# A change to a kernel

A Trainium2 kernel in raw Bass. Each change is traced through the code before it is run; then its result is given, and at the end why.

## The inputs

From the reference program:

~~~python
kernel_name = 'mk_cond_seq_d2_seqx_r4_9a159a'
~~~

The reference program's inputs, by name, type and shape:

~~~text
x: float32 [64, 64, 256]
cond_1024: float32 [64, 256]
mask_BxS_bf0: bool [64, 64]
L0_cond_Wqkv: float32 [256, 768]
L0_cond_Wproj: float32 [256, 256]
L0_cond_bproj: float32 [256]
L0_cond_W1: float32 [256, 1024]
L0_cond_b1: float32 [1024]
L0_cond_W2: float32 [1024, 256]
L0_cond_b2: float32 [256]
L0_cond_g1: float32 [256]
L0_cond_be1: float32 [256]
L0_cond_g2: float32 [256]
L0_cond_be2: float32 [256]
L0_cond_Wada: float32 [256, 1536]
L0_cond_bada: float32 [1536]
L1_cond_w_adaln1: float32 [512, 256]
L1_cond_b_adaln1: float32 [512]
L1_cond_w_adaln2: float32 [512, 256]
L1_cond_b_adaln2: float32 [512]
L1_cond_wq: float32 [256, 256]
L1_cond_bq: float32 [256]
L1_cond_wk: float32 [256, 256]
L1_cond_bk: float32 [256]
L1_cond_wv: float32 [256, 256]
L1_cond_bv: float32 [256]
L1_cond_wo: float32 [256, 256]
L1_cond_bo: float32 [256]
L1_cond_w1: float32 [1024, 256]
L1_cond_b1: float32 [1024]
L1_cond_w2: float32 [256, 1024]
L1_cond_b2: float32 [256]
~~~

## The kernel

This version passes the check below. Parts that the changes do not touch are left out, as marked.

~~~python
from contextlib import ExitStack
import numpy as np
import concourse.bass as bass
from concourse import mybir
F32 = mybir.dt.float32
F32R = mybir.dt.float32r
BF16 = mybir.dt.bfloat16
U8 = mybir.dt.uint8
ALU = mybir.AluOpType
ACT = mybir.ActivationFunctionType
AX = mybir.AxisListType
P = 128
NSEQ, S, D = 64, 64, 256
H, HD = 16, 16
MLP = 1024
BS = 8
NB = NSEQ // BS
BT = BS * S
NT = BT // P
KT = D // P
MC = MLP // P
PAIRS = P // (2 * HD)
PP = H // 4
VW = 2 * HD
PARTS = (range(0, NT - 1), range(NT - 1, NT))
# ... lines 26 to 28 left out
COLS = {}
# ... lines 30 to 36 left out
class Step:
    def __init__(self, n):
        def at(i):
            return (i, i // NB, i % NB) if 0 <= i < 2 * NB else None
        self.attn, self.mlp, self.nxt = at(n), at(n - 1), at(n + 1)
# ... lines 42 to 44 left out
def wait(eng, sem, value):
    if isinstance(value, int) and value <= 0:
        return
    eng.wait_ge(sem, value)
def build(nc, a, out):
    with ExitStack() as ctx:
        def sb(name, shape, dt=F32):
            return ctx.enter_context(nc.sbuf_tensor(name, shape, dt))
        def sem(name):
            return ctx.enter_context(nc.semaphore(name))
        def sems(name):
            return [sem(f"{name}_l0"), sem(f"{name}_l1")]
        ident = sb("ident", [P, P])
# ... lines 58 to 79 left out
        xm = [sb(f"xm_{part}", [P, KT, BT], F32R) for part in ("hi", "lo")]
        gate_bias = sb("gate_bias", [P, 2, D])
        gate_a = sb("gate_a", [P, NT, D])
        stats_a_buf = sb("stats_a", [P, NT, 6])
        mv_a = sb("mv_a", [P, NT, 2])
        ve_a = sb("ve_a", [P, NT])
        rstd_a = sb("rstd_a", [P, NT])
        qsel = sb("qsel", [P, KT, BS, 2, S])
        kpar = sb("kpar", [P, KT, 2, BT])
        vals = sb("vals", [P, BS, PP, 2, VW])
# ... lines 90 to 99 stand in the diff
        pad_bf = sb("pad_bf", [P, BT], BF16)
        table_tmp = pad_bf[:, 0:2 * KT * NSEQ].bitcast(F32).rearrange("p (k n) -> p k n", k=KT)
        gate_m = sb("gate_m", [P, NT, D])
        stats_m = sb("stats_m", [P, NT, 6])
        mv_m = sb("mv_m", [P, NT, 2])
# ... lines 105 to 108 left out
        hid = [sb(f"hid_{part}", [P, MC, BT], F32R) for part in ("hi", "lo")]
        hid_full = sb("hid_full", [P, MC // 2, BT])
        gated_m = sb("gated_m", [P, 2, D])
        tmp_mod = sb("tmp_mod", [P, 2, BT])
        parts, at = [], 0
        for cols_k in (6 * D, 3 * D, MLP):
            parts.append(early[:, at:at + KT * cols_k].rearrange("p (k n) -> p k n", k=KT))
            at += KT * cols_k
        wada, stage_wqkv0, stage_w1_0 = parts
        stage_wqkv = [stage_wqkv0, stage[:, 0:KT * 3 * D].rearrange("p (k n) -> p k n", k=KT)]
        stage_w1 = [stage_w1_0, stage[:, :].rearrange("p (k n) -> p k n", k=KT)]
        stage_w2 = stage[:, :].rearrange("p (c d) -> p c d", c=MC)
        wad1 = probsT[:, :, :].rearrange("p k n -> p (k n)").rearrange("p (k n) -> p k n", k=KT)
        wad2 = x_attn[0][:, :, :].rearrange("p t d -> p (t d)").rearrange("p (k n) -> p k n", k=KT)
        bada_gates, gates = gated_a[0:NSEQ, :, :], gated_m[0:NSEQ, :, :]
# ... lines 124 to 130 stand in the diff
        mid_dram = nc.dram_tensor("between_layers", [NB * BT, D], F32, kind="Internal").ap()
        gate_dram = nc.dram_tensor("gate_table", [2, NSEQ, D], F32, kind="Internal").ap()
        ident_loaded, const_loaded, cond_loaded, cols_loaded = sem("ident_loaded"), sem("const_loaded"), sem("cond_loaded"), sem("cols_loaded")
        bada_loaded = sem("bada_loaded")
        rows_loaded, wada_a_loaded, wada_loaded, wad1_loaded = sem("rows_loaded"), sem("wada_a_loaded"), sem("wada_loaded"), sem("wad1_loaded")
        wqkv_loaded, wproj_loaded, w1_loaded, w2_loaded = sems("wqkv_loaded"), sems("wproj_loaded"), sems("w1_loaded"), sems("w2_loaded")
        zeroed, setup_dve, setup_exp = sem("zeroed"), sem("setup_dve"), sem("setup_exp")
        bk_ready, pool_const = sem("bk_ready"), sem("pool_const")
        silu_ready, mods_done, gates_done, fold_done = sem("silu_ready"), sem("mods_done"), sem("gates_done"), sem("fold_done")
        tables_ready, gates_ready = sem("tables_ready"), sem("gates_ready")
        gates_stored, x_stored = sem("gates_stored"), sem("x_stored")
        x_loaded = [sem(f"x_loaded{i}") for i in range(2)]
        gate_a_loaded, gate_m_loaded = sem("gate_a_loaded"), sem("gate_m_loaded")
        pad_loaded, pad_ready = sem("pad_loaded"), sem("pad_ready")
        stats_done_a, var_done_a, rstd_done_a, xn_done_a = sem("stats_done_a"), sem("var_done_a"), sem("rstd_done_a"), sem("xn_done_a")
        aggr_done_a = sem("aggr_done_a")
        xnT_done_a, mod_mul_a, mod_add_a = sem("xnT_done_a"), sem("mod_mul_a"), sem("mod_add_a")
        hi_done_a, lo_done_a, hi_done_m, lo_done_m = sem("hi_done_a"), sem("lo_done_a"), sem("hi_done_m"), sem("lo_done_m")
        wqkv_hi, wqkv_lo, w1_hi, w1_lo = sems("wqkv_hi"), sems("wqkv_lo"), sems("w1_hi"), sems("w1_lo")
        w2_hi, w2_lo = sems("w2_hi"), sems("w2_lo")
        hid_hi_done, hid_lo_done = sem("hid_hi_done"), sem("hid_lo_done")
        qk_done, v_done = sem("qk_done"), sem("v_done")
        q_act, k_act, k_dve = sem("q_by_act"), sem("k_by_act"), sem("k_by_dve")
        v_act, v_dve = sem("v_by_act"), sem("v_by_dve")
# ... lines 155 to 162 stand in the diff
        proj_gated = sem("proj_gated")
        bias_a, bias_m = sem("gated_bias_a"), sem("gated_bias_m")
        stats_done_m, aggr_done_m, var_done_m, rstd_done_m, xn_done_m = sem("stats_done_m"), sem("aggr_done_m"), sem("var_done_m"), sem("rstd_done_m"), sem("xn_done_m")
        xnT_done_m, mod_mul_m, mod_add_m = sem("xnT_done_m"), sem("mod_mul_m"), sem("mod_add_m")
        up_done, gelu_done, down_done = sem("up_done"), sem("gelu_done"), sem("down_done")
        res_m_ready, mlp_out = sem("res_m_ready"), sem("mlp_out")
        down_gated = sem("down_gated")
        def proj_read(n, tiles):
            return (proj_gated if n < NB else attn_out, NT * n + tiles)
        def up_bank(c):
            return bank_o[c - 2] if c in (2, 3) else bank_l[c % 2]
        def probs_of(n, x):
            return probs[:, (BS * n + x) % 6, :]
# ... lines 176 to 181 left out
        def col(name, k=0):
            at = COLS[name][0] + k
# ... lines 184 to 188 left out
        def _(sp):
# ... lines 190 to 227 left out
            def step(st):
                if st.attn:
                    n, l, b = st.attn
                if st.mlp:
                    m, lm, bm = st.mlp
                if not st.attn:
                    for t in range(NT):
                        sp.wait_ge(mlp_out, NT * m + t + 1)
                        sp.dma_start(out_v[bm][:, t, :], x_attn[m % 2][:, t, :]).then_inc(x_stored, 16)
                    return
                if st.nxt and n > 0:
                    sp.wait_ge(attn_out, NT * n)
                    load_x(n + 1)
                if l == 1 and b < NB - 1:
                    sp.wait_ge(pad_ready, b + 1)
                    load_pad((b + 1) * BT)
                if n == 2:
                    sp.wait_ge(w2_lo[0], MC)
                    load_stage(stage_wqkv[1], "wqkv1", wqkv_loaded[1])
                if n == NB - 1:
                    sp.wait_ge(wqkv_lo[1], KT)
                    load_stage(stage_w1[1], "w1_1", w1_loaded[1])
                if l == 0 and b < NB - 1:
                    sp.wait_ge(attn_out, NT * (n + 1))
                    load_gate(0, gate_a, b + 1, gate_a_loaded)
                if st.mlp and lm == 0 and bm < NB - 1:
                    sp.wait_ge(down_gated, NT * (m + 1))
                    load_gate(1, gate_m, bm + 1, gate_m_loaded)
                if st.mlp:
                    sp.wait_ge(mlp_out, NT * (m + 1))
                    sp.dma_start((mid_v if lm == 0 else out_v)[bm], x_attn[m % 2][:, :, :]).then_inc(x_stored, 16)
                if n == NB:
                    sp.wait_ge(w1_lo[1], KT)
                    sp.dma_start(stage_w2[:, :, :], a["w2_1"].rearrange("(k p) n -> p k n", p=P)).then_inc(w2_loaded[1], 16)
            schedule(step)
            sp.wait_ge(x_stored, 16 * (2 * NB - 1 + NT))
        @block.tensor
        def _(pe):
            seen = set()
            def first_use(sem_, value=16):
                if sem_.name not in seen:
                    seen.add(sem_.name)
                    pe.wait_ge(sem_, value)
            def norm_transposes(n, xn_done, done, banks, free):
                for part, tiles in enumerate(PARTS):
                    wait(pe, xn_done, NT * n + tiles.stop)
                    for k in range(KT):
                        if part == 0:
                            free(k)
                        for t in tiles:
                            mm = pe.transpose(banks[k][:, t * P:(t + 1) * P], xn[:, t, k * P:(k + 1) * P], ident[:, :])
                        if part == 1:
                            mm.then_inc(done, 1)
            def split_products(out_, lhs, rhs, hi_ready=None, rest_ready=None):
                terms = ((0, 0), (1, 0), (0, 1))
                passes = [(k, w, x) for k in range(KT) for w, x in terms[:2]] + [(k, *terms[2]) for k in range(KT)]
                for i, (k, w, x) in enumerate(passes):
# ... lines 285 to 288 left out
                    mm = pe.matmul(out_, lhs(k, w, x), rhs(k, w, x), start=(i == 0), stop=(i == len(passes) - 1))
# ... lines 290 to 300 left out
            def qkv(n, l, st_mlp):
# ... lines 302 to 304 left out
                for j in range(KT):
                    for c, bank in enumerate((q_bank[j], k_bank[j])):
                        at = c * D + j * P
# ... lines 308 to 317 left out
            def scores(n, l, b, g):
                if g == 0:
                    wait(pe, q_act, 4 * n + 4)
                    wait(pe, k_act, 2 * n + 2)
                    wait(pe, k_dve, 2 * n + 2)
                    if l == 1:
                        wait(pe, pad_ready, b + 1)
                    else:
                        first_use(const_loaded, 32)
                else:
                    wait(pe, shifted, BS * n + 2 * g)
                for u in range(2):
                    r = slice(u * S, (u + 1) * S)
                    if l == 0:
                        dst, mask = bank_s[u][:, :].rearrange("p (x k) -> p x k", k=S), causal[r, :].unsqueeze(1).to_broadcast([S, H // 2, S])
                    else:
                        dst = bank_s[u][:, :].rearrange("p (s x k) -> p s x k", s=2, k=S)
                        mask = pad_bf[r, g * P:(g + 1) * P].rearrange("p (s k) -> p s k", s=2).unsqueeze(2).to_broadcast([S, 2, H // 4, S])
                    pe.matmul(dst, both_halves[r, :], mask, start=True, stop=False)
                for s in (2 * g, 2 * g + 1):
                    for j in range(KT):
                        for u in range(2):
                            r, at, last = slice(u * S, (u + 1) * S), (s % 2 * KT + j) * P, s % 2 == 1 and j == KT - 1
                            mm = pe.matmul(bank_s[u][:, at:at + P].rearrange("p (e k) -> p e k", e=2), qsel[r, j, s, :, :].rearrange("p a q -> p (a q)"),
                                           kpar[r, j, :, s * S:(s + 1) * S], start=False, stop=last)
# ... lines 343 to 349 stand in the diff
                else:
                    wait(pe, probsT_ready, BS * n + x - 1)
# ... lines 352 to 370 stand in the diff
                if t == 0 and n > 0:
                    wait(pe, gelu_done, MC * (n - 1) + 4)
                for s in range(2):
                    for a in range(2):
                        for pp in range(PP):
                            to, at = a * P + s * S, (s * KT + pp // 2) * P + a * S
                            mm = pe.matmul(attn_num[pp * VW:(pp + 1) * VW, to:to + S], vals[:, 2 * t + s, pp, a, :], probsT[:, pp % 2, at:at + S], start=True, stop=True)
# ... lines 378 to 383 stand in the diff
                mm.then_inc(proj_done, 1)
            def up(m, l, c):
                if c == 2:
                    wait(pe, *proj_read(m, NT))
                elif c == 3 and m < 2 * NB - 1:
                    wait(pe, v_act, 8 * (m + 1) + 4)
                    wait(pe, v_dve, 8 * (m + 1) + 4)
                elif c == 3:
                    wait(pe, attnT_ready, NT * (m + 1))
                else:
                    wait(pe, gelu_done, MC * m + {4: 1, 5: 2, 6: 5, 7: 6}[c])
                split_products(up_bank(c)[:, :], lambda k, w, x: w1[w][:, k, c * P:(c + 1) * P], lambda k, w, x: xm[x][:, k, :]).then_inc(up_done, 1)
            def up_first_two(m, l):
# ... lines 397 to 405 left out
                for c in range(2):
                    for k in range(KT):
                        if c == 0:
                            wait(pe, lo_done_m, KT * m + k + 1)
                        mm = pe.matmul(bank_l[c][:, :], w1[0][:, k, c * P:(c + 1) * P], xm[1][:, k, :], start=False, stop=(k == KT - 1))
                    mm.then_inc(up_done, 1)
            def down(m, l, t, first=0, end=MC, alone=False):
                bank = (bank_s if alone else bank_l)[t % 2]
                if first == 0 and t >= 2:
                    wait(pe, *down_read(m, t - 1))
                elif first == 0 and not alone:
                    wait(pe, gelu_done, MC * m + 7 + t)
                for c in range(first, end):
                    if t == 0:
                        wait(pe, hid_lo_done, MC * m + c + 1)
                        first_use(w2_lo[l], MC)
                    for x, w in ((0, 0), (0, 1), (1, 0)):
                        mm = pe.matmul(bank[:, 0:D], hid[x][:, c, t * P:(t + 1) * P], w2[w][:, c, :], start=(c == x == w == 0), stop=(c == MC - 1 and x == 1))
                if end == MC:
                    mm.then_inc(down_done, 1)
# ... lines 426 to 428 left out
            def mods(bank, weights, vec):
                for i, w in enumerate(weights):
                    for j in range(KT):
                        for k in range(KT):
                            o0 = (i * KT + j) * NSEQ
                            mm = pe.matmul(bank[:, o0:o0 + NSEQ], w[:, k, j * P:(j + 1) * P], vec[:, k, :], start=(k == 0), stop=(k == KT - 1))
                mm.then_inc(mods_done, 1)
            def mods_m0_and_gates():
# ... lines 437 to 439 left out
                for g, at in enumerate((2, 5)):
                    for k in range(KT):
                        mm = pe.matmul(bank_o[0][0:NSEQ, g * D:(g + 1) * D], siluT[:, k, :], wada[:, k, at * D:(at + 1) * D], start=(k == 0), stop=(k == KT - 1))
                mm.then_inc(gates_done, 1)
            def mods_l1_and_fold():
# ... lines 445 to 448 left out
                for k in range(KT):
                    mm = pe.matmul(bank_l[0][:, 0:D], bv_wide[:, k, :], wproj[1][:, k, :], start=(k == 0), stop=(k == KT - 1))
# ... lines 451 to 460 left out
            def step(st):
# ... lines 462 to 469 left out
                if st.mlp:
                    m, lm, bm = st.mlp
                if not st.attn:
# ... lines 473 to 478 left out
                    for t in range(NT):
                        down(m, lm, t, alone=True)
                    return
                scores(n, l, b, 0)
                if n == 0:
                    mods_l1_and_fold()
                if st.mlp:
                    up_first_two(m, lm)
                    for c in range(2, MC // 2):
                        up(m, lm, c)
                scores(n, l, b, 1)
# ... lines 490 to 533 stand in the diff
            bv_wide = cols[:, COLS["bv"][0]:COLS["bv"][0] + KT].unsqueeze(2).to_broadcast([P, KT, P])
            pe.wait_ge(cols_loaded, 16)
            schedule(step)
        @block.vector
        def _(dve):
# ... lines 539 to 542 left out
            def variances(n, part, st_, mv, ve, done, aggr, var, read):
# ... lines 544 to 550 left out
                dve.tensor_scalar(ve[:, tiles.start:tiles.stop], mv[:, tiles.start:tiles.stop, 1], EPS, None, ALU.add).then_inc(var, 1)
            def normalise(n, part, x, mv, rstd, rstd_done, done):
                wait(dve, rstd_done, 2 * n + part + 1)
                for t in PARTS[part]:
                    dve.tensor_scalar(xn[:, t, :], x[:, t, :], mv[:, t, 0:1], rstd[:, t:t + 1], ALU.subtract, ALU.mult).then_inc(done, 1)
# ... lines 556 to 576 left out
            def rest(n, hi, lo, tiles=range(KT)):
                for k in tiles:
                    wait(dve, hi, KT * n + k + 1)
                    dve.tensor_tensor(xm[1][:, k, :], tmp_mod[:, k, :], xm[0][:, k, :].bitcast(F32), ALU.subtract).then_inc(lo, 1)
            def tile_stats_a(n, t):
                tile_stats(n, x_in[n % 2], t, (x_loaded[n % 2], 16 * (n // 2 + 1)), stats_a_buf, stats_done_a, aggr_done_a)
            def variances_a(n, part):
                variances(n, part, stats_a_buf, mv_a, ve_a, stats_done_a, aggr_done_a, var_done_a, xn_done_a)
            def stats_a(n):
                for t in range(NT):
                    tile_stats_a(n, t)
                for part in range(2):
                    variances_a(n, part)
            def normalise_a(n, m=-1, parts=(0, 1)):
                wait(dve, xnT_done_m, KT * (m + 1))
                for part in parts:
                    normalise(n, part, x_in[n % 2], mv_a, rstd_a, rstd_done_a, xn_done_a)
            def modulate_a(n, l, b, m=None, soon=False):
                modulate(n, l, b, 0, bank_s, xnT_done_a, mod_mul_a, mod_add_a, None if m is None else (lo_done_m, KT * (m + 1)), soon)
            def tile_stats_m(m, t):
                tile_stats(m, x_attn[m % 2], t, (attn_out, NT * m + t + 1), stats_m, stats_done_m, aggr_done_m)
            def variances_m(m, part):
                variances(m, part, stats_m, mv_m, ve_m, stats_done_m, aggr_done_m, var_done_m, xn_done_m)
# ... lines 600 to 611 left out
            def values(n, t):
                wait(dve, v_done, NT * n + max(t + 1, 2))
                wait(dve, pv_done, NT * n)
# ... lines 615 to 618 left out
            def pad_mask(n, b):
                wait(dve, pad_loaded, 16 * (b + 1))
                wait(dve, scores_done, BS * n)
                dve.tensor_scalar(pad_bf[:, :], pad_u8[:, :], MASKED, None, ALU.mult).then_inc(pad_ready, 1)
            def shift(n, x):
                at, src = (y.rearrange("p (g k) -> p g k", k=S) for y in (probs_of(n, x), bank_s[x % 2][:, :]))
                wait(dve, scores_done, BS * n + x + 1)
                dve.tensor_reduce(row_max[:, x % 2, :], src, AX.X, ALU.max).then_inc(max_done, 1)
                wait(dve, max_done, BS * n + x + 1)
                wait(dve, probsT_done, BS * n + x - 5)
                dve.tensor_tensor(at, src, row_max[:, x % 2, :].unsqueeze(2).to_broadcast([P, H // 2, S]), ALU.subtract).then_inc(shifted, 1)
# ... lines 630 to 648 stand in the diff
                    wait(dve, gate_a_loaded, 32 * (b + 1))
                    dve.tensor_tensor(gated_a[:, t % 2, :], bank_o[0][:, 0:D], gate_a[:, t, :], ALU.mult).then_inc(proj_gated, 1)
                    wait(dve, proj_gated, NT * b + t + 1)
                    src = gated_a[:, t % 2, :]
                else:
                    src = bank_o[0][:, 0:D]
                wait(dve, res_a_ready, NT * n + t + 1)
                wait(dve, x_stored, 16 * (n - 1))
                dve.tensor_tensor(x_attn[n % 2][:, t, :], src, x_in[n % 2][:, t, :], ALU.add).then_inc(attn_out, 1)
            def add_down(m, l, b, t, banks=bank_l):
                wait(dve, down_done, NT * m + t + 1)
                if l == 0:
                    wait(dve, gate_m_loaded, 32 * (b + 1))
                    dve.tensor_tensor(gated_m[:, t % 2, :], banks[t % 2][:, 0:D], gate_m[:, t, :], ALU.mult).then_inc(down_gated, 1)
                    wait(dve, down_gated, NT * b + t + 1)
                    src = gated_m[:, t % 2, :]
                else:
                    src = banks[t % 2][:, 0:D]
                wait(dve, res_m_ready, NT * m + t + 1)
                dve.tensor_tensor(x_attn[m % 2][:, t, :], src, x_attn[m % 2][:, t, :], ALU.add).then_inc(mlp_out, 1)
            dve.wait_ge(setup_exp, 1)
            dve.tensor_scalar(siluT[:, :, :], siluT[:, :, :], 1.0, None, ALU.add).then_inc(setup_dve, 1)
            dve.wait_ge(setup_dve, 1)
            dve.reciprocal(siluT[:, :, :], siluT[:, :, :]).then_inc(setup_dve, 1)
# ... lines 673 to 677 left out
            for i, name in enumerate(("bada_sc_a", "bada_sc_m", "sc1_1", "sc2_1")):
                at = COLS[name][0]
# ... lines 680 to 722 left out
            def step(st):
                m = None
                if st.mlp:
                    m, lm, bm = st.mlp
# ... lines 727 to 739 left out
                if st.mlp:
                    modulate(m, lm, bm, 1, bank_l, xnT_done_m, mod_mul_m, mod_add_m, (lo_done_a, KT * (n + 1)))
                values(n, 0)
                values(n, 1)
                if st.mlp:
                    rest(m, hi_done_m, lo_done_m)
                if n == 0:
                    table_m0_and_gates()
                shift(n, 0)
                shift(n, 1)
                values(n, 2)
# ... lines 751 to 805 stand in the diff
            def queries(n, l, j):
                wait(act, qk_done, 4 * n + 2 * j + 1)
                wait(act, scores_done, BS * n)
                for x, name in enumerate(("pair0", "pair1")):
                    bias = 0.0 if l == 0 else bq_par[:, 2 * j + x:2 * j + x + 1]
                    act.activation(qsel[:, j, :, x, :], q_bank[j][:, :].rearrange("p (s q) -> p s q", q=S), ACT.Identity, bias=bias, scale=col(name)).then_inc(q_act, 1)
# ... lines 812 to 816 left out
            def values(n, t):
                wait(act, v_done, NT * n + max(t + 1, 2))
                wait(act, pv_done, NT * n)
                src = v_at[t][0:S, :].rearrange("p (a b e d) -> p a b e d", a=PP, b=2, e=2)
                for e in range(2):
                    dst = vals[e * S:(e + 1) * S, 2 * t, :, :, e * HD:(e + 1) * HD]
                    act.activation(dst, src[:, :, :, e, :], ACT.Copy).then_inc(v_act, 1)
            def exps(n, s):
                wait(act, shifted, BS * n + s + 1)
                act.activation(probs_of(n, s), probs_of(n, s), ACT.Exp, scale=SCALE).then_inc(probs_ready, 1)
            def read_probsT(n, s):
# ... lines 828 to 837 stand in the diff
            def gelu(m, l, c):
                wait(act, up_done, MC * m + c + 1)
                wait(act, hid_lo_done, MC * m + c - 3)
                act.activation(hid_full[:, c % 4, :], up_bank(c)[:, :], ACT.Gelu, bias=col(f"b1_{l}", c)).then_inc(gelu_done, 1)
            def hidden_hi(m, c):
                if m == c == 0:
                    for done in (wqkv_lo[0], w1_lo[0]):
                        act.wait_ge(done, KT)
                    act.wait_ge(mods_done, 2)
                    act.wait_ge(gates_done, 1)
                wait(act, gelu_done, MC * m + c + 1)
                if c == 0:
                    wait(act, down_done, NT * m)
                act.activation(hid[0][:, c, :], hid_full[:, c % 4, :], ACT.Copy).then_inc(hid_hi_done, 1)
            def modulated_hi(n, add, hi, read=None):
                if read:
                    wait(act, *read)
                for k in range(KT):
                    wait(act, add, KT * n + k + 1)
                    act.activation(xm[0][:, k, :], tmp_mod[:, k, :], ACT.Copy).then_inc(hi, 1)
            def weights_hi(stages, w, loaded, hi):
                act.wait_ge(loaded, 16 * KT)
                for k in range(KT):
                    act.activation(w[0][:, k, :], stages[:, k, :], ACT.Copy).then_inc(hi, 1)
# ... lines 862 to 877 left out
            def step(st):
                if st.mlp:
                    m, lm, bm = st.mlp
# ... lines 881 to 899 left out
                exps(n, 0)
                exps(n, 1)
                if n == 0:
                    w2_rounded(0)
                if n == NB + 1:
                    act.wait_ge(down_done, NT * NB)
                    w2_rounded(1)
                if st.mlp:
                    gelu(m, lm, 0)
                    gelu(m, lm, 1)
# ... lines 910 to 954 stand in the diff
        @block.gpsimd
        def _(pool):
            def rstd(n, part, ve, out_, var, xn_done, done):
                at = slice(PARTS[part].start, PARTS[part].stop)
                wait(pool, var, 2 * n + part + 1)
                wait(pool, xn_done, NT * n)
                pool.tensor_tensor(out_[:, at], ve[:, at], half_neg[:, at], ALU.pow).then_inc(done, 1)
            def rstd_attn(n, part):
                rstd(n, part, ve_a, rstd_a, var_done_a, xn_done_a, rstd_done_a)
            def rstd_mlp(m, part):
                rstd(m, part, ve_m, rstd_m, var_done_m, xn_done_m, rstd_done_m)
            def residual(i, l, b, kind, tiles=range(NT)):
                x, gate, loaded, ready, gated, bias, xn_done = ((x_in[i % 2], gate_a, gate_a_loaded, res_a_ready, bias_a, row(f"bproj_{l}"), xn_done_a) if kind == "a" else
                                                                (x_attn[i % 2], gate_m, gate_m_loaded, res_m_ready, bias_m, row(f"b2_{l}"), xn_done_m))
                if l == 0:
                    wait(pool, loaded, 32 * (b + 1))
                wait(pool, xn_done, NT * (i + 1))
                for t in tiles:
                    if l == 0:
# ... lines 974 to 979 stand in the diff
                    pool.tensor_tensor(w[1][:, k, :], stages[:, k, :], w[0][:, k, :].bitcast(F32), ALU.subtract).then_inc(lo, 1)
            def w2_rest(l):
                for c in range(0, MC, 4):
                    pool.wait_ge(w2_hi[l], c + 4)
                    pool.tensor_tensor(w2[1][:, c:c + 4, :], stage_w2[:, c:c + 4, :], w2[0][:, c:c + 4, :].bitcast(F32), ALU.subtract).then_inc(w2_lo[l], 4)
            def hidden_rest(m, c):
# ... lines 986 to 988 left out
                wait(pool, hid_hi_done, MC * m + c + 1)
# ... lines 990 to 999 left out
            def step(st):
                if st.mlp:
                    m, lm, bm = st.mlp
                if not st.attn:
                    residual(*st.mlp, "m")
                    for c in range(MC):
# ... lines 1006 to 1008 left out
                if n == NB:
                    pool.wait_ge(tables_ready, 4)
                if st.mlp:
                    wait(pool, lo_done_m, KT * (m + 1))
# ... lines 1013 to 1033 stand in the diff
                    rstd_mlp(n, part)
            schedule(step)
def layer_columns(v):
    return np.asarray(v).reshape(-1, P).T
def by_pair_parity(w):
    w = np.asarray(w)
    return w.reshape(PP, 2, 2 * HD, -1).transpose(1, 0, 2, 3).reshape(w.shape)
def kernel(**inputs):
# ... lines 1042 to 1060 left out
    arrays = {
# ... lines 1062 to 1067 left out
        "ident": np.eye(P, dtype=f32), "both_halves": np.tile(np.eye(S), (2, 2)).astype(bf16),
# ... lines 1069 to 1083 left out
~~~

## The check

Each version is built for the chip and then run in the instruction-level simulator with its race detector on. The run must end, and the outputs must be finite and agree with the reference within bounds. A version can fail by a data race, a semaphore race, a deadlock, NaN or inf, wrong values, a read of memory that it has not written, or a refusal by the build. The simulator fills memory that was never written with NaN and refuses most reads of bytes that still belong to an earlier tile.

## Change 1, to the kernel above

~~~diff
--- before.py
+++ after.py
@@ -90,10 +90,8 @@
         probs = sb("probs", [P, 6, H // 2 * S])
         probsT = sb("probsT", [P, 2, H // 2 * S])
         row_max = sb("row_max", [P, 2, H // 2])
-        sums = sb("sums", [P, 2, 2 * KT, 2, 2])
-        recip = sb("recip", [P, H])
-        wide = sb("wide", [P, H, HD])
-        spread = sb("spread", [P, KT, P])
+        sums = sb("sums", [P, 2, 2, H // 2])
+        recip = sb("recip", [P, 2, 2, H // 2])
         attnT = sb("attnT", [P, KT, BT])
         gated_a = sb("gated_a", [P, 2, D])
         pad_u8 = sb("pad_u8", [P, BT], U8)
@@ -124,7 +122,7 @@
         bank_s = [ctx.enter_context(nc.psum_tensor(f"bank_s{i}", [P, 512], F32)) for i in range(2)]
         bank_t = [ctx.enter_context(nc.psum_tensor(f"bank_t{i}", [P, 512], F32)) for i in range(2)]
         bank_o = [ctx.enter_context(nc.psum_tensor(f"bank_o{i}", [P, 512], F32)) for i in range(2)]
-        attn_num, recipT = bank_o[1][:, 0:D], bank_o[0][:, D:2 * D]
+        attn_num = bank_o[1][:, 0:D]
         bank_l = [ctx.enter_context(nc.psum_tensor(f"bank_l{i}", [P, 512], F32)) for i in range(2)]
         q_bank, k_bank = (bank_t[0], bank_s[0]), (bank_t[1], bank_s[1])
         v_at = (bank_o[1][:, 0:D], bank_o[1][:, D:2 * D], bank_t[0][:, 0:D], bank_t[1][:, 0:D])
@@ -155,8 +153,7 @@
         scores_done, max_done, shifted, probs_ready = sem("scores_done"), sem("max_done"), sem("shifted"), sem("probs_ready")
         probsT_done, probsT_ready, pv_done = sem("probsT_done"), sem("probsT_ready"), sem("pv_done")
         sums_done, recip_ready = sem("sums_done"), sem("recip_ready")
-        wide_ready = sem("wide_ready")
-        spread_done, spread_ready = sem("spread_done"), sem("spread_ready")
+        normed = sem("probs_normed")
         attnT_ready = sem("attnT_ready")
         proj_done = sem("proj_done")
         res_a_ready, attn_out = sem("res_a_ready"), sem("attn_out")
@@ -343,7 +340,7 @@
                             if last:
                                 mm.then_inc(scores_done, 1)
             def probs_transposes(n, x):
-                wait(pe, probs_ready, BS * n + x + 1)
+                wait(pe, normed, BS * n + x + 1)
                 if x < 2:
                     wait(pe, v_act, 8 * n + 6 + 2 * x)
                     wait(pe, v_dve, 8 * n + 6 + 2 * x)
@@ -352,19 +349,6 @@
                 for i in range(4):
                     mm = pe.transpose(bank_t[x % 2][:, i * P:(i + 1) * P], probs_of(n, x)[:, i * P:(i + 1) * P], ident[:, :])
                 mm.then_inc(probsT_done, 1)
-            def spread_recips(n, t):
-                wait(pe, wide_ready, NT * n + t + 1)
-                wait(pe, spread_ready, NT * n + t)
-                if t > 0:
-                    wait(pe, *proj_read(n, t))
-                elif n > 0:
-                    wait(pe, *proj_read(n - 1, NT))
-                    wait(pe, gelu_done, MC * (n - 1) + 3)
-                else:
-                    pe.wait_ge(gates_ready, 2)
-                for s in range(2):
-                    mm = pe.transpose(recipT[:, s * P:(s + 1) * P], wide[:, s * H // 2:(s + 1) * H // 2, :].rearrange("p h d -> p (h d)"), ident[:, :])
-                mm.then_inc(spread_done, 1)
             def pv(n, t):
                 wait(pe, probsT_ready, BS * n + 2 * t + 2)
                 wait(pe, attnT_ready, NT * n + t)
@@ -378,6 +362,12 @@
                 mm.then_inc(pv_done, 1)
             def project(n, l, t):
                 first_use(wproj_loaded[l])
+                if n == t == 0:
+                    pe.wait_ge(gates_ready, 2)
+                elif t == 0:
+                    wait(pe, *proj_read(n - 1, NT))
+                else:
+                    wait(pe, *proj_read(n, t))
                 wait(pe, attnT_ready, NT * n + t + 1)
                 for k in range(KT):
                     mm = pe.matmul(bank_o[0][:, 0:D], attnT[:, k, t * P:(t + 1) * P], wproj[l][:, k, :], start=(k == 0), stop=(k == KT - 1))
@@ -490,44 +480,41 @@
                 def both(what, g):
                     for s in (2 * g, 2 * g + 1):
                         what(n, s)
-                both(probs_transposes, 0)
                 if st.mlp:
                     up(m, lm, 4)
                     up(m, lm, 5)
+                    scores(n, l, b, 2)
+                both(probs_transposes, 0)
+                if st.mlp:
+                    up(m, lm, 6)
+                else:
+                    scores(n, l, b, 2)
                 pv(n, 0)
-                spread_recips(n, 0)
-                scores(n, l, b, 2)
-                if st.mlp:
-                    up(m, lm, 6)
+                if st.mlp:
                     up(m, lm, 7)
+                scores(n, l, b, 3)
                 project(n, l, 0)
-                scores(n, l, b, 3)
                 if st.mlp:
                     down(m, lm, 0)
+                    down(m, lm, 1, 0, 5)
                 both(probs_transposes, 1)
                 if st.mlp:
-                    down(m, lm, 1, 0, 4)
+                    down(m, lm, 1, 5, MC)
                 pv(n, 1)
-                spread_recips(n, 1)
-                if st.mlp:
-                    down(m, lm, 1, 4, MC)
+                if st.mlp:
+                    down(m, lm, 2, 0, 4)
                 project(n, l, 1)
                 both(probs_transposes, 2)
                 if st.mlp:
-                    down(m, lm, 2, 0, 4)
+                    down(m, lm, 2, 4, MC)
                 pv(n, 2)
-                spread_recips(n, 2)
-                if st.mlp:
-                    down(m, lm, 2, 4, MC)
-                project(n, l, 2)
-                for s in (6, 7):
-                    probs_transposes(n, s)
                 if st.nxt:
                     transposes_a(st.nxt[0], after_step=n)
+                both(probs_transposes, 3)
                 if st.mlp:
                     down(m, lm, 3, 0, 4)
+                project(n, l, 2)
                 pv(n, 3)
-                spread_recips(n, 3)
                 if st.mlp:
                     down(m, lm, 3, 4, MC)
                 project(n, l, 3)
@@ -630,19 +617,18 @@
             def row_sums(n, g):
                 for x in (2 * g, 2 * g + 1):
                     wait(dve, probs_ready, BS * n + x + 1)
-                    dve.tensor_reduce(sums[:, g % 2, :, x % 2, :], probs_of(n, x).rearrange("p (x e k) -> p x e k", e=2, k=S), AX.X, ALU.add).then_inc(sums_done, 1)
+                    if x < 2:
+                        wait(dve, recip_ready, NT * n)
+                    dve.tensor_reduce(sums[:, g % 2, x % 2, :], probs_of(n, x).rearrange("p (h k) -> p h k", k=S), AX.X, ALU.add).then_inc(sums_done, 1)
             def recips(n, g):
                 wait(dve, sums_done, 2 * (NT * n + g + 1))
-                wait(dve, wide_ready, NT * n + g)
-                dve.reciprocal(recip[:, :], sums[:, g % 2, :, :, :].rearrange("p x u e -> p (x u e)")).then_inc(recip_ready, 1)
+                wait(dve, normed, BS * n + 2 * g - 2)
+                dve.reciprocal(recip[:, g % 2, :, :], sums[:, g % 2, :, :]).then_inc(recip_ready, 1)
+            def normalise_probs(n, g):
                 wait(dve, recip_ready, NT * n + g + 1)
-                wait(dve, spread_done, NT * n + g)
-                dve.tensor_copy(wide[:, :, :], recip[:, :].unsqueeze(2).to_broadcast([P, H, HD])).then_inc(wide_ready, 1)
-            def divide(n, t):
-                wait(dve, spread_ready, NT * n + t + 1)
-                wait(dve, pv_done, NT * n + t + 1)
-                num = attn_num.rearrange("p (a q) -> p a q", a=KT)
-                dve.tensor_tensor(attnT[:, :, t * P:(t + 1) * P], num, spread[:, :, :], ALU.mult).then_inc(attnT_ready, 1)
+                for x in (2 * g, 2 * g + 1):
+                    at = probs_of(n, x).rearrange("p (h k) -> p h k", k=S)
+                    dve.tensor_tensor(at, at, recip[:, g % 2, x % 2, :].unsqueeze(2).to_broadcast([P, H // 2, S]), ALU.mult).then_inc(normed, 1)
             def add_projection(n, l, b, t):
                 wait(dve, proj_done, NT * n + t + 1)
                 if l == 0:
@@ -751,55 +737,50 @@
                 values(n, 3)
                 if n == 0:
                     tables_l1_and_fold()
-                def meanwhile(g):
-                    if g == 1 and st.nxt and n > 0:
-                        for t in range(NT - 1):
-                            tile_stats_a(n + 1, t)
-                    if g == 3 and st.nxt and n > 0:
-                        normalise_a(n + 1, m if st.mlp else -1)
-                    if g == 4 and st.nxt:
-                        rest(n + 1, hi_done_a, lo_done_a)
-                    if g == 4:
-                        variances_m(n, 0)
-                def afterwards(g):
-                    if g == 2 and st.nxt and n > 0:
-                        tile_stats_a(n + 1, NT - 1)
-                        for part in range(2):
-                            variances_a(n + 1, part)
-                    if g == 3 and st.nxt and st.nxt[1] == 1:
-                        pad_mask(st.nxt[0], st.nxt[2])
-                    if g == 4:
-                        variances_m(n, 1)
-                        if st.mlp:
-                            add_down(m, lm, bm, NT - 1)
                 row_sums(n, 0)
+                recips(n, 0)
                 shift(n, 2)
                 shift(n, 3)
-                recips(n, 0)
-                for g in range(1, BS // 2 + 1):
-                    if g == BS // 2 and st.nxt:
-                        modulate_a(*st.nxt, m)
-                    divide(n, g - 1)
-                    if g == 1:
-                        shift(n, 4)
-                        shift(n, 5)
-                    if g == 2:
-                        row_sums(n, 2)
-                    if g in (2, 3):
-                        recips(n, g)
-                    if st.mlp and g > 1:
-                        add_down(m, lm, bm, g - 2)
-                    meanwhile(g)
-                    add_projection(n, l, b, g - 1)
-                    tile_stats_m(n, g - 1)
-                    if g == 1:
-                        shift(n, 6)
-                        shift(n, 7)
-                        row_sums(n, 1)
-                        recips(n, 1)
-                    if g == 2:
-                        row_sums(n, 3)
-                    afterwards(g)
+                normalise_probs(n, 0)
+                shift(n, 4)
+                shift(n, 5)
+                if st.nxt and n > 0:
+                    stats_a(n + 1)
+                shift(n, 6)
+                shift(n, 7)
+                add_projection(n, l, b, 0)
+                tile_stats_m(n, 0)
+                row_sums(n, 1)
+                recips(n, 1)
+                normalise_probs(n, 1)
+                if st.mlp:
+                    add_down(m, lm, bm, 0)
+                row_sums(n, 2)
+                recips(n, 2)
+                row_sums(n, 3)
+                recips(n, 3)
+                if st.nxt and n > 0:
+                    normalise_a(n + 1, m if st.mlp else -1)
+                add_projection(n, l, b, 1)
+                tile_stats_m(n, 1)
+                if st.mlp:
+                    add_down(m, lm, bm, 1)
+                if st.nxt and st.nxt[1] == 1:
+                    pad_mask(st.nxt[0], st.nxt[2])
+                if st.nxt:
+                    modulate_a(*st.nxt, m)
+                add_projection(n, l, b, 2)
+                tile_stats_m(n, 2)
+                if st.mlp:
+                    add_down(m, lm, bm, 2)
+                if st.nxt:
+                    rest(n + 1, hi_done_a, lo_done_a)
+                variances_m(n, 0)
+                add_projection(n, l, b, 3)
+                tile_stats_m(n, 3)
+                variances_m(n, 1)
+                if st.mlp:
+                    add_down(m, lm, bm, NT - 1)
             schedule(step)
         @block.scalar
         def _(act):
@@ -828,10 +809,10 @@
                 wait(act, probsT_done, BS * n + s + 1)
                 wait(act, pv_done, NT * n + s // 2)
                 act.activation(probsT[:, s % 2, :], bank_t[s % 2][:, :], ACT.Copy).then_inc(probsT_ready, 1)
-            def read_spread(n, t):
-                wait(act, spread_done, NT * n + t + 1)
-                wait(act, attnT_ready, NT * n + t)
-                act.activation(spread[:, :, :].rearrange("p a (s q) -> p s a q", s=2), recipT.rearrange("p (s a q) -> p s a q", s=2, a=2), ACT.Copy).then_inc(spread_ready, 1)
+            def read_attn(n, t):
+                wait(act, pv_done, NT * n + t + 1)
+                wait(act, proj_done, NT * (n - 1) + t + 1)
+                act.activation(attnT[:, :, t * P:(t + 1) * P], attn_num.rearrange("p (a q) -> p a q", a=KT), ACT.Copy).then_inc(attnT_ready, 1)
             def load_gelu():
                 act.wait_ge(pool_const, 1)
                 act.activation(gelu_carrier[:, :], half_neg[:, 0:1], ACT.Gelu)
@@ -910,45 +891,38 @@
                     hidden_hi(m, 0)
                     hidden_hi(m, 1)
                     gelu(m, lm, 2)
-                read_probsT(n, 0)
-                read_probsT(n, 1)
-                if st.mlp:
                     gelu(m, lm, 3)
                     hidden_hi(m, 2)
                     gelu(m, lm, 4)
-                else:
-                    exps(n, 2)
-                    exps(n, 3)
-                read_spread(n, 0)
-                if st.mlp:
                     hidden_hi(m, 3)
                     gelu(m, lm, 5)
+                read_probsT(n, 0)
+                read_probsT(n, 1)
+                if st.mlp:
                     hidden_hi(m, 4)
+                    gelu(m, lm, 6)
                     hidden_hi(m, 5)
-                    for c in (6, 7):
-                        gelu(m, lm, c)
-                        hidden_hi(m, c)
-                    exps(n, 2)
-                    exps(n, 3)
-                for g in range(2, BS // 2):
-                    read_probsT(n, 2 * g - 2)
-                    read_probsT(n, 2 * g - 1)
-                    if g == 2:
-                        exps(n, 4)
-                        exps(n, 5)
-                    read_spread(n, g - 1)
-                    if g == 2:
-                        exps(n, 6)
-                        exps(n, 7)
-                    if n == NB - 1 and g == 2:
+                read_attn(n, 0)
+                if st.mlp:
+                    gelu(m, lm, 7)
+                    hidden_hi(m, 6)
+                    hidden_hi(m, 7)
+                for x in range(2, BS):
+                    exps(n, x)
+                for t in range(1, NT):
+                    if n == NB - 1 and t == 2:
                         act.wait_ge(v_done, NT * NB)
                         weights_hi(stage_wqkv[1], wqkv, wqkv_loaded[1], wqkv_hi[1])
-                    if n == NB and g == 2:
+                    if n == NB and t == 2:
                         act.wait_ge(up_done, MC * NB)
                         weights_hi(stage_w1[1], w1, w1_loaded[1], w1_hi[1])
-                read_probsT(n, 6)
-                read_probsT(n, 7)
-                read_spread(n, 3)
+                    read_probsT(n, 2 * t)
+                    read_probsT(n, 2 * t + 1)
+                    if t == NT - 1:
+                        read_attn(n, 2)
+                    elif t == 1:
+                        read_attn(n, 1)
+                read_attn(n, 3)
                 if st.nxt:
                     modulated_hi(st.nxt[0], mod_add_a, hi_done_a)
             schedule(step)
@@ -974,6 +948,11 @@
                         pool.tensor_tensor(gate_bias[:, t % 2, :], gate[:, t, :], bias, ALU.mult).then_inc(gated, 1)
                         wait(pool, gated, NT * b + t + 1)
                     pool.tensor_tensor(x[:, t, :], x[:, t, :], gate_bias[:, t % 2, :] if l == 0 else bias, ALU.add).then_inc(ready, 1)
+            def normalise_probs(n, g):
+                wait(pool, recip_ready, NT * n + g + 1)
+                for x in (2 * g, 2 * g + 1):
+                    at = probs_of(n, x).rearrange("p (h k) -> p h k", k=S)
+                    pool.tensor_tensor(at, at, recip[:, g % 2, x % 2, :].unsqueeze(2).to_broadcast([P, H // 2, S]), ALU.mult).then_inc(normed, 1)
             def weights_rest(stages, w, hi, lo):
                 for k in range(KT):
                     pool.wait_ge(hi, k + 1)
@@ -1013,21 +992,23 @@
                 if n == 0:
                     weights_rest(stage_w1[0], w1, w1_hi[0], w1_lo[0])
                     w2_rest(0)
-                residual(n, l, b, "a", (0, 1))
+                residual(n, l, b, "a")
                 if n == NB + 1:
                     w2_rest(1)
                 if st.mlp:
                     for c in range(MC):
                         hidden_rest(m, c)
+                if st.nxt and n > 0:
+                    for part in range(2):
+                        rstd_attn(n + 1, part)
+                if st.mlp:
                     residual(*st.mlp, "m", (0, 1))
-                residual(n, l, b, "a", (2, 3))
+                normalise_probs(n, 2)
+                normalise_probs(n, 3)
                 if st.mlp:
                     residual(*st.mlp, "m", (2, 3))
                 if n == NB - 1:
                     weights_rest(stage_wqkv[1], wqkv, wqkv_hi[1], wqkv_lo[1])
-                if st.nxt and n > 0:
-                    for part in range(2):
-                        rstd_attn(n + 1, part)
                 if n == NB:
                     weights_rest(stage_w1[1], w1, w1_hi[1], w1_lo[1])
                 for part in range(2):
~~~

### Trace

1. The diff, hunk by hunk.
 - Buffers: `sums` becomes [P,2,2,8] and `recip` [P,2,2,8]; `wide` and `spread` go. SBUF use shrinks.
 - PSUM: `recipT` (bank_o[0], upper half) goes.
 - Semaphores: `normed` replaces `wide_ready`, `spread_done` and `spread_ready`.
 - PE: `probs_transposes` waits on `normed`. `spread_recips` goes, its bank_o[0] waits moving partly into `project`. The step is reordered.
 - DVE: `row_sums` and `recips` are reshaped, `normalise_probs` replaces `divide`, and the step is unrolled.
 - ACT: `read_attn` copies bank_o[1] into `attnT`. `exps` and GELU calls move.
 - Pool: gains `normalise_probs` for groups 2 and 3; `residual` and `rstd_attn` move.

2. Values. `probs_of(n,x)` is [P,512], viewed as 8 heads of 64 keys. `row_sums` gives 8 sums in `sums[:, g%2, x%2, :]`, `recips` inverts 16, and the multiply broadcasts each over its own 64 keys. Scaling a row before the product equals dividing after it. `pv` writes `to = a*P + s*S`; `read_attn` splits the same columns as (a q), so `attnT[:, a, t*128 + s*64 + q]` gets what `divide` put there.

3. Legality. Pool touches only `probs` and `recip`, both SBUF; the Trainium skill's PSUM page bars Pool from PSUM alone. ACT reads PSUM in fp32 and writes SBUF.

4. `recip` slots. `recips(n,2)` overwrites slot 0, read by `normalise_probs(n,0)`: `wait(dve, normed, BS*n + 2*g - 2)` is 8n+2, after x=0,1. `recips(n,3)` waits 8n+4. `recips(n+1,0)` waits 8n+6, after Pool's x=4,5, and `recips(n+1,1)` waits 8n+8. For n=0 the values -2 and 0 are skipped and nothing was read yet. Closed.

5. `sums` slots. `row_sums(n,2)` reuses slot 0 after `normalise_probs(n,0)` waited `recip_ready` 4n+1. `row_sums(n,3)` follows the wait for 4n+2. `row_sums(n+1,0)` has `wait(dve, recip_ready, NT*n)`, which is 4(n+1) there.

6. `probs` slots. Index 8n+4 is multiplied by Pool after `recip_ready` 4n+3, which follows `sums_done` 8n+6 and so the exp. PE reads it at `normed` 8n+5. Its slot is next overwritten at index 8n+10, `shift(n+1,2)`, which waits `probsT_done` 8(n+1)+2-5 = 8n+5, the transpose of x=4. `shift(n,6)` waits 8n+1, the transpose of x=0. Each writer follows the reader.

7. `normed` is incremented by two engines. Can a wait be met by the wrong increments? In step 0 DVE gives 1 to 4 and Pool 5 to 8. Pool's first multiply waits `recip_ready` 3, from `recips(0,2)`, issued on DVE after both multiplies of `normalise_probs(0,1)`. `recips(0,2)` itself waits only for `normed` 2, so increments 3 and 4 precede it by DVE queue order. The Trainium skill gives VectorE's queue as strict FIFO and says the next op does not start until the pipe empties, but warns that this is not a visibility fence. No data is passed on the strength of it here: PE's wait at 3 or 4 needs increments by the DVE writer, and Pool's count can intrude only if a later DVE op signals before an earlier one. The residual risk is the checker's view.

8. The other direction: can DVE's increment 9 precede Pool's 8? `add_projection(0,3)` waits `proj_done` 4, behind `project(0,3)`, `attnT_ready` 4, `pv(0,3)`, `probsT_ready` 8 and transpose x=7, which waits `normed` 8. DVE passes that before `normalise_probs(1,0)`. Steps 7 and 15 have the same chain. Ordered.

9. bank_o[0]. The removed block held `gelu_done` MC*(n-1)+3, protecting `up_bank(2)`. Does `project(n,l,0)` overwrite it unread? `pv(n,0)`, earlier on PE, waits `gelu_done` MC*(n-1)+4, which includes c=2. `gates_ready` 2 is kept for n=0. For t>0, `proj_read(n,t)` covers the DVE read; at n=NB, t=0 it is `proj_gated` 32, the final layer-0 count.

10. bank_o[1] and `attnT`. `pv(n,t)` waits `attnT_ready` 4n+t, ACT's read of the previous tile. `read_attn` waits `pv_done` 4n+t+1 and `proj_done` 4(n-1)+t+1, the last reader of that `attnT` slice. `up(m,l,3)` at the end waits `attnT_ready`, whose counts are unchanged. The QKV writes' own waits are left out, but PE has already passed `attnT_ready` 4n+4 in `project`.

11. Deadlock, first half of an mlp step. PE runs up 4, up 5, scores 2 (needs `shifted` 8n+4), transposes 0, 1 (need DVE's multiply), up 6, pv 0, up 7, scores 3, project 0.
 - DVE's shifts 2 and 3 need only scores 1.
 - ACT issues gelu 3, 4 and 5 before `read_probsT(n,0)`. Gelu 4 needs `hid_lo_done` 8m+1, and Pool's `residual(n,l,b,"a")` before it waits only on the previous step's normalise and a gate load.
 - Gelu 6 needs up 6, before pv 0. Gelu 7 comes after `read_attn(n,0)`, and up 7 waits for `gelu_done` 8m+6, already issued.
 - Shifts 6 and 7 need scores 3, which needs `shifted` 8n+6 from shifts 4 and 5.
No cycle.

12. Second half.
 - `down(m,lm,2)` needs `add_down` 0, which needs down 0 and Pool's `residual(*st.mlp,"m",(0,1))`. Pool reaches that after `rstd_attn(n+1)`, fed by `stats_a(n+1)` before shift 6.
 - Transposes 4, 5 need `recips(n,2)`, after `add_down` 0; down 0 is already issued.
 - `normalise_a(n+1)` precedes `add_projection` 1, so `transposes_a` can run after pv 2.
 - ACT skips `read_attn(n,2)` at t=2. `read_probsT(n,6)` needs pv 2, not project 2; `read_attn(n,2)` follows `read_probsT(n,7)`, ahead of project 2 and pv 3.
 - `rest(n+1)` needs ACT's `modulated_hi`, after pv 3. That needs down 3's first part, hence `add_down` 1, issued before `modulate_a`. Closed.

13. n=0 and n=15. Without an mlp, scores 2 follows transposes 0, 1, whose multiply needs no score beyond group 1. At n=15 the `st.nxt` branches drop out. At n=7 and n=8 the ACT weight copies precede transposes that wait only on earlier work, and Pool's rests of those weights come after its multiplies.

14. `residual` over four tiles rewrites `gate_bias[:, 0]` at t=2, which t=0 read. Both are Pool instructions over the same partitions, and the skill says core k starts instruction N+1 only after its share of N. Pool also waits for the t=1 multiply, which comes after the t=0 add, before it issues the t=2 multiply, so the read precedes the write.

15. Moved `transposes_a` writes bank_s before transposes 6, 7. Its free condition is in lines left out. PE has already waited `normed` 8n+6, which followed `recips(n,2)`, after shifts 6 and 7 on DVE, so the scores were read. Closed.

16. Weighing. No fault was met in slots, banks, values or progress. The riskiest access is the shared `normed` count with Pool's in-place multiply; Pool's wait on `recip_ready` 4n+3 orders it after DVE's four increments, and `add_projection(n,3)` orders the return. A semaphore race is the remaining possibility. The forecast is a pass.

Verdict before the run: it passes the check (chance of passing: 75 in 100).

### Result

The version failed with a data race.

~~~text
RaceCondition: Single-core race (core 0)
WRITE(gate_m) without proper synchronization with prior op READ(gate_m) which is Pool instruction #60, but this WRITE is only synchronized with Pool instructions through #59. The current op is SDMA packets on HWDGE queue of SP (qSPDynamicHW) engines 0,1,2,3,4,5,6,7,8,9,10,11,12,13,14,15 (#31 on engine 0).
Prior Instruction I-13080 :  PL TensorTensor out=[dt.float32@gate_bias_set+256:[[512, 128], [1, 256]]] in=[dt.float32@gate_m_set+768:[[1024, 128], [1, 256]], dt.float32@rows_set+512:[[1024, 128], [1, 256]]] op=AluOpType.mult  update:S[gated_bias_m]++1
Current Instruction I-89 :  SP DMACopy wait:S[down_gated]>=4 out=[dt.float32@gate_m_set:[[1024, 64], [256, 4], [1, 256]]] in=[dt.float32@gate_table_set+18432:[[0, 64], [512, 4], [1, 256]]] queue=qSPDynamicHW mode=Copy oob_is_err=True cce_op=AluOpType.bypass single_packet=False ant_dge_precooked=False  update:S[gate_m_loaded]+=16
~~~

## Trying a fix

The message sets Pool #60, the `residual` multiply reading `gate_m` tile 3 (offset 768), against SP's load of the next batch's `gate_m` after `down_gated` >= 4. In `add_down`, DVE signals `down_gated` before waiting for that tile's `res_m_ready`. The fourth signal is therefore ordered only after tile 2's residual, Pool #59. Previously Pool ran `rstd_attn(n + 1, part)` after `residual(*st.mlp, "m", (2, 3))`; DVE's `normalise_a` waited for it before the last `add_down`, supplying the missing order. Moving `rstd_attn` earlier removed that order. SP must wait for both readers. `bias_m` counts precisely Pool's gate reads, so a wait for `NT * (m + 1)` repairs this and keeps the move. `gate_a` needs none: `attn_out` follows each tile's `res_a_ready`.

~~~diff
--- before.py
+++ after.py
@@ -250,4 +250,5 @@
                 if st.mlp and lm == 0 and bm < NB - 1:
                     sp.wait_ge(down_gated, NT * (m + 1))
+                    sp.wait_ge(bias_m, NT * (m + 1))
                     load_gate(1, gate_m, bm + 1, gate_m_loaded)
                 if st.mlp:
~~~

The load now follows DVE's four reads and Pool's four reads of each batch. Pool cannot raise `bias_m` for the next batch before that load, because `residual` waits for `gate_m_loaded`, so the count is exact. No cycle is added: SP's following `mlp_out` wait already requires the same Pool residuals. No memory is added. The remaining risk is another order that the moved `rstd_attn` or the shared `normed` count hides. Chance of passing: 84 in 100.

The patched version passed the check.

The pass confirms that waiting for Pool's `bias_m` as well as DVE's `down_gated` closes the race, with the moved `rstd_attn` and the rest of the change kept. The patch cures the fault. No second fault appeared in the check; the patched version was not run on a chip.

## Why change 1 failed

**Rule, from the message and code.** A DMA overwrite has to come after every other engine's compute reads of the buffer, either by a wait for each reader or through a signal that itself follows them all. A count raised by one engine covers another engine's reads only as far as a wait in front of it reaches.

**Earlier protection.** SP's wait was the same before the change; the cover came from the place of `rstd_attn` on Pool's queue, a side effect that nothing in SP's code names.

**On a chip.** Nothing holds the DMA back if Pool is late, so the next block's gates could enter this bias; the Trainium skill describes engines as unsynchronised without semaphores.

The trace in hindsight. No step visited SP's reload of `gate_m`. Step 12 came closest: "Pool reaches that after `rstd_attn(n+1)`, fed by `stats_a(n+1)` before shift 6". It used the new Pool order only to look for a cycle, and never asked which ordering the old position supplied. Step 14 took up `residual` but tested only `gate_bias`, leaving out the gate table read by the same multiply.

The printed lines were enough to see it. Step 16's "No fault was met in slots, banks, values or progress" therefore covered too little. Its riskiest item, the shared `normed` count, was not what the checker reported, and the patched version passed with that count untouched. The slot and wait numbers in steps 4 to 6 hold.

To carry over. When a change moves an instruction that signals another engine, list the earlier reads on its queue that the signal also covered. For each buffer a DMA reloads, check that its waits cover the last read by every engine, here Pool as well as DVE.
